# Placement of the early expert-table stages within the vector engine's schedule for iteration B-2

A Trainium2 kernel in raw Bass, reviewed for correctness before it was run.

## The reference

~~~python
import numpy as np
import jax
import jax.numpy as jnp
def _softmax(x, axis=-1):
    return jax.nn.softmax(x, axis=axis)
def _gelu(x):
    return jax.nn.gelu(x, approximate=True)
def _silu(x):
    return jax.nn.silu(x)
def _sigmoid(x):
    return jax.nn.sigmoid(x)
def _layernorm(x, axis=-1, eps=1e-05):
    m = jnp.mean(x, axis=axis, keepdims=True)
    v = jnp.var(x, axis=axis, keepdims=True)
    return (x - m) / jnp.sqrt(v + eps)
def _scatter_add(tgt, idx, src, axis=0):
    return tgt.at[idx].add(src)
def _segment_sum(src, seg, n):
    return jax.ops.segment_sum(src, seg, n)
kernel_name = 'mk_xattn_ffn_d1_seqx_r4_f3a2e8'
def setup_inputs(seed: int=0):
    np.random.seed(seed)
    _w = jnp.asarray
    def _rec_inputs():
        import jax
        import jax.numpy as jnp
        _rk = jax.random.key(seed)
        x = 7.22e-05 + 1 * jax.random.normal(jax.random.fold_in(_rk, 1), (8, 256, 256), jnp.float32)
        _lenS = 256 - jax.random.randint(jax.random.fold_in(_rk, 7), (8,), 0, max(1, 256 // 4) + 1, jnp.int32)
        _lenS2 = 256 - jax.random.randint(jax.random.fold_in(_rk, 8), (8,), 0, max(1, 256 // 4) + 1, jnp.int32)
        _ctx_1024P = jax.random.normal(jax.random.fold_in(_rk, 11), (8, 16, 256), jnp.float32)
        _ctx_1024c = jax.random.dirichlet(jax.random.fold_in(_rk, 511), 0.3 * jnp.ones((16,), jnp.float32), (8, 256))
        _ctx_1024t = jnp.einsum('bsk,bkd->bsd', _ctx_1024c, _ctx_1024P)
        _ctx_1024t = _ctx_1024t * jax.lax.rsqrt(jnp.mean(jnp.square(_ctx_1024t)) + 1e-12) * 0.953939
        ctx_1024 = 4.13588e-05 + 0.999923 * (_ctx_1024t + 0.3 * jax.random.normal(jax.random.fold_in(_rk, 611), (8, 256, 256), jnp.float32))
        _validS = jnp.arange(256)[None, :] < _lenS[:, None]
        _validS2 = jnp.arange(256)[None, :] < _lenS2[:, None]
        _causal = jnp.tril(jnp.ones((256, 256), dtype=bool))
        mask_Bx1x1xS2_fk0 = jnp.where(jnp.broadcast_to(_validS2[:, None, None, :], (8, 1, 1, 256)), 0.0, 1.0).astype(jnp.float32)
        return (x, ctx_1024, mask_Bx1x1xS2_fk0)
    x, ctx_1024, mask_Bx1x1xS2_fk0 = _rec_inputs()
    def _L0_xattn_setup():
        import jax, jax.numpy as jnp
        import numpy as np
        NUM_HEADS = 16
        MODEL_DIM = 256
        DEPTH = MODEL_DIM // NUM_HEADS
        def _split_heads(x):
            B, S, _ = x.shape
            return x.reshape(B, S, NUM_HEADS, DEPTH).transpose(0, 2, 1, 3)
        key = jax.random.key(seed)
        ks = jax.random.split(key, 12)
        B, S, D = (4, 512, MODEL_DIM)
        scale = 1.0 / np.sqrt(D)
        inp = {'query': jax.random.normal(ks[0], (B, S, D), jnp.float32), 'key': jax.random.normal(ks[1], (B, S, D), jnp.float32), 'value': jax.random.normal(ks[2], (B, S, D), jnp.float32), 'mask': jax.random.randint(ks[3], (B, 1, 1, S), 0, 2).astype(jnp.float32), 'Wq': jax.random.normal(ks[4], (D, D), jnp.float32) * scale, 'bq': jnp.zeros((D,), jnp.float32), 'Wk': jax.random.normal(ks[5], (D, D), jnp.float32) * scale, 'bk': jnp.zeros((D,), jnp.float32), 'Wv': jax.random.normal(ks[6], (D, D), jnp.float32) * scale, 'bv': jnp.zeros((D,), jnp.float32), 'Wo': jax.random.normal(ks[7], (D, D), jnp.float32) * scale, 'bo': jnp.zeros((D,), jnp.float32)}
        return inp
    _L0_xattn_all = _L0_xattn_setup()
    _L0_xattn_in = {k: v for k, v in _L0_xattn_all.items() if k in ('Wq', 'bq', 'Wk', 'bk', 'Wv', 'bv', 'Wo', 'bo')}
    del _L0_xattn_all
    def _L0_ffn_setup():
        import jax, jax.numpy as jnp
        import numpy as np
        N_EMBD = 256
        N_EXP = 8
        TOP_K = 2
        CAPACITY = 1024
        D_FF = 3 * N_EMBD
        key = jax.random.key(seed)
        k1, k2, k3, k4 = jax.random.split(key, 4)
        x = jax.random.normal(k1, (8, 512, N_EMBD), dtype=jnp.float32)
        w_gate = jax.random.normal(k2, (N_EMBD, N_EXP), dtype=jnp.float32) * 0.02
        c_fc = jax.random.normal(k3, (N_EXP, N_EMBD, D_FF), dtype=jnp.float32) * 0.02
        c_proj = jax.random.normal(k4, (N_EXP, D_FF // 2, N_EMBD), dtype=jnp.float32) * 0.02
        return {'x': x, 'w_gate': w_gate, 'c_fc': c_fc, 'c_proj': c_proj}
    _L0_ffn_all = _L0_ffn_setup()
    _L0_ffn_in = {k: v for k, v in _L0_ffn_all.items() if k in ('w_gate', 'c_fc', 'c_proj')}
    del _L0_ffn_all
    return {'x': x, 'ctx_1024': ctx_1024, 'mask_Bx1x1xS2_fk0': mask_Bx1x1xS2_fk0, 'L0_xattn_Wq': _L0_xattn_in['Wq'], 'L0_xattn_bq': _L0_xattn_in['bq'], 'L0_xattn_Wk': _L0_xattn_in['Wk'], 'L0_xattn_bk': _L0_xattn_in['bk'], 'L0_xattn_Wv': _L0_xattn_in['Wv'], 'L0_xattn_bv': _L0_xattn_in['bv'], 'L0_xattn_Wo': _L0_xattn_in['Wo'], 'L0_xattn_bo': _L0_xattn_in['bo'], 'L0_ffn_w_gate': _L0_ffn_in['w_gate'], 'L0_ffn_c_fc': _L0_ffn_in['c_fc'], 'L0_ffn_c_proj': _L0_ffn_in['c_proj']}
def reference(x, ctx_1024, mask_Bx1x1xS2_fk0, L0_xattn_Wq, L0_xattn_bq, L0_xattn_Wk, L0_xattn_bk, L0_xattn_Wv, L0_xattn_bv, L0_xattn_Wo, L0_xattn_bo, L0_ffn_w_gate, L0_ffn_c_fc, L0_ffn_c_proj):
    import jax
    import jax.numpy as jnp
    def _L0_xattn_ref(query, key, value, mask, Wq, bq, Wk, bk, Wv, bv, Wo, bo):
        import jax, jax.numpy as jnp
        import numpy as np
        NUM_HEADS = 16
        MODEL_DIM = 256
        DEPTH = MODEL_DIM // NUM_HEADS
        def _split_heads(x):
            B, S, _ = x.shape
            return x.reshape(B, S, NUM_HEADS, DEPTH).transpose(0, 2, 1, 3)
        q = _split_heads(query @ Wq + bq)
        k = _split_heads(key @ Wk + bk)
        v = _split_heads(value @ Wv + bv)
        logits = jnp.einsum('bhqd,bhkd->bhqk', q, k) / jnp.sqrt(jnp.float32(DEPTH))
        logits = logits + mask * -1000000000.0
        attn = jax.nn.softmax(logits, axis=-1)
        ctx = jnp.einsum('bhqk,bhkd->bhqd', attn, v)
        B, H, Sq, d = ctx.shape
        concat = ctx.transpose(0, 2, 1, 3).reshape(B, Sq, H * d)
        return concat @ Wo + bo
    def _L0_ffn_ref(x, w_gate, c_fc, c_proj):
        import jax, jax.numpy as jnp
        import numpy as np
        N_EMBD = 256
        N_EXP = 8
        TOP_K = 2
        CAPACITY = 1024
        D_FF = 3 * N_EMBD
        B, T, d = x.shape
        N = B * T
        xf = x.reshape(N, d)
        scores = jax.nn.softmax(xf @ w_gate, axis=-1)
        weights, idx = jax.lax.top_k(scores, TOP_K)
        flat_e = idx.reshape(-1)
        tok = jnp.repeat(jnp.arange(N), TOP_K)
        oh = jax.nn.one_hot(flat_e, N_EXP, dtype=jnp.int32)
        pos = (jnp.cumsum(oh, axis=0) * oh).sum(-1) - 1
        valid = pos < CAPACITY
        pos_c = jnp.where(valid, pos, 0)
        vmask = valid.astype(x.dtype)[:, None]
        exp_x = jnp.zeros((N_EXP, CAPACITY, d), x.dtype)
        exp_x = exp_x.at[flat_e, pos_c].add(xf[tok] * vmask)
        h = jnp.einsum('ecd,edf->ecf', exp_x, c_fc)
        a, g = jnp.split(h, 2, axis=-1)
        h = jax.nn.silu(a) * g
        exp_out = jnp.einsum('ecf,efd->ecd', h, c_proj)
        gathered = exp_out[flat_e, pos_c]
        w = weights.reshape(-1)[:, None] * vmask
        out = (gathered * w).reshape(N, TOP_K, d).sum(axis=1)
        return out.reshape(B, T, d)
    x = x + _L0_xattn_ref(_layernorm(x, axis=-1), ctx_1024, ctx_1024, mask_Bx1x1xS2_fk0, L0_xattn_Wq, L0_xattn_bq, L0_xattn_Wk, L0_xattn_bk, L0_xattn_Wv, L0_xattn_bv, L0_xattn_Wo, L0_xattn_bo)
    x = x + _L0_ffn_ref(_layernorm(x, axis=-1), L0_ffn_w_gate, L0_ffn_c_fc, L0_ffn_c_proj)
    return x
_drawn_inputs = setup_inputs
def setup_inputs(seed=0):
    import zlib
    import numpy as np
    out = dict(_drawn_inputs(seed))
    spreads = {'L0_xattn_bq': (0.0, 0.386),
     'L0_xattn_bk': (0.0, 0.8),
     'L0_xattn_bv': (0.0, 0.1),
     'L0_xattn_bo': (0.0, 0.1)}
    factors = {'L0_ffn_w_gate': 8.0, 'L0_ffn_c_fc': 8.0, 'L0_ffn_c_proj': 8.0}
    for name, (base, spread) in spreads.items():
        noise = np.random.default_rng([zlib.crc32(name.encode()), seed]).standard_normal(out[name].shape)
        drawn = base * np.exp(spread * noise) if base else spread * noise
        out[name] = jnp.asarray(drawn.astype(out[name].dtype))
    for name, factor in factors.items():
        out[name] = (out[name] * factor).astype(out[name].dtype)
    return out
~~~

## The kernel before

This version deadlocked:

~~~text
DeadlockException: Deadlock detected!
simulate(): machine quiescent with 42 timeline(s) still parked — deadlock:
  core 0 I-1289: parked on SemWait { wait: SyncWait { sync_type: semaphore, id: 191, ant_name: Some("slot_ready"), wait_mode: sem_ge_imm, wait_value: Some(5), wait_reg: None }, receive_overhead_ns: 8 }
  core 0 I-2191: parked on SemWait { wait: SyncWait { sync_type: semaphore, id: 168, ant_name: Some("st_ready"), wait_mode: sem_ge_imm, wait_value: Some(101), wait_reg: None }, receive_overhead_ns: 4 }
  core 0 I-325: parked on SemWait { wait: SyncWait { sync_type: semaphore, id: 173, ant_name: Some("xmid_ready"), wait_mode: sem_ge_imm, wait_value: Some(6), wait_reg: None }, receive_overhead_ns: 0 }
  core 0 I-3861: parked on DeviceAcquire { device: Engine { engine: PE, component: WAIT_STAGE }, role: OTHER, parts: DeviceParts { mask: 65535, mode: 0 } }
  core 0 I-3861: parked on SemWait { wait: SyncWait { sync_type: semaphore, id: 199, ant_name: Some("cnt_read"), wait_mode: sem_ge_imm, wait_value: Some(1), wait_reg: None }, receive_overhead_ns: 29 }
  core 0 I-3862: parked on DeviceAcquire { device: Engine { engine: PE, component: WAIT_STAGE }, role: OTHER, parts: DeviceParts { mask: 65535, mode: 0 } }
  core 0 I-3864: parked on DeviceAcquire { device: Engine { engine: PE, component: WAIT_STAGE }, role: OTHER, parts: DeviceParts { mask: 65535, mode: 0 } }
[cut]
~~~

Parts that the change does not touch are left out, as marked.

~~~python
from contextlib import ExitStack
import numpy as np
import concourse.bass as bass
from concourse import mybir
F32 = mybir.dt.float32
BF16 = mybir.dt.bfloat16
U32 = mybir.dt.uint32
I32 = mybir.dt.int32
ALU = mybir.AluOpType
ACT = mybir.ActivationFunctionType
AX = mybir.AxisListType
P = 128
B, S, D, H = 8, 256, 256, 16
DH = D // H
E, TOPK, CAP = 8, 2, 1024
FF = 384
NT = B * S // P
TB = S // P
KC = D // P
FC = FF // P
UNITS = 16
NPROB = 6
QUAD = 4
EPS = 1e-5
MASK_BIG = -1e9
RW = D + 2
PAD_TOK = B * S
REGION = CAP + P
XROWS = E * REGION + 3 * P
SLOT_LOST = 1 << 17
MAXPAIR = (B * S * TOPK // P + E - 1 + 1) // 2
MAXBLK = 2 * MAXPAIR + 2
LATE = 4
AHEAD = 12
KNOWN = B - 3
PEELED = AHEAD
RESTBLK = MAXBLK - AHEAD
MATCH_K = (0, 1, 0)
MATCH_Q = (1, 0, 0)
ROWS3 = 3 * DH
KQ_LOADS = 9
R_MASK = 6 * DH
R_MAX = R_MASK + 3
R_END = R_MAX + 3
AT = {
    "CT": 0, "K": 1, "XT": 5, "Q": 7, "second K": 9, "second Q": 10,
    "second K of the first": 2, "second Q of the first": 8, "start of 1": 7, "lead": 7, "lead of 2": 4,
    "NM0": 11, "NM1": 2, "PF": 3, "V": 4, "WO": 6, "X2": 12, "LG": 13, "BO": 12,
    "values": 5,
    "copy rows": 12, "gate exps": 15,
    "split 0": 9, "split 1": 0, "product 0": 13, "product 1": 2, "turn": 3, "slots": 5,
    "residual": 7, "stats2": 8, "stats1": 11, "normalize2": 10, "choice": 14, "counted": 15,
    "gates": 1, "bias": 11,
    "counts": 1, "first full": 4, "first taken": 6, "first experts": 11, "first table": 12,
    "rows 0": 1, "rows 1": 3, "up 0": 8, "hidden a": 10, "hidden g": 13,
}
LAST_MISC = {0: [("PF", B - 3)], 1: [("NM1", B - 1)], 6: [("WO", B - 2)]}
GATES = 4
TAIL_MISC = [("X2", B - 2), ("WO", B - 1), ("LG", B - 2), ("X2", B - 1), ("PF", B - 2),
             ("LG", B - 1), ("PF", B - 1), ("CNT", B)]
MISC_PLAN = (("PF", -2), ("NM1", 0), ("WO", -1), ("V", 1), ("NM0", 1), ("X2", -1), ("LG", -1))
PROJECTION = ("CT", "XT", "Q", "K")
UNREAD = {(B - 3, 9): 0, (B - 3, 11): 1, (B - 2, 0): 2, (B - 2, 9): 3, (B - 2, 11): 4}
ITERATIONS = range(-2, B)
def projected(it):
    if it == -2:
        return (0, 1)
    return (it + 2,) if 0 <= it < B - 2 else ()
def start_unit(n):
    if n < 2:
        return UNITS * -2 + n * AT["start of 1"]
    return UNITS * (n - 2) - (AT["lead of 2"] if n == 2 else AT["lead"])
def projected_at(it, unit, after):
    return [n for n in range(B) if start_unit(n) + after == UNITS * it + unit]
def second_at(it, unit, kind):
    return ([n for n in projected_at(it, unit, AT[kind + " of the first"]) if n < 2] +
            [n for n in projected_at(it, unit, AT[kind]) if n >= 2])
def misc_at(it, unit):
    if it == B - 1:
        return LAST_MISC.get(unit, [])
    pieces = [(kind, n) for kind in PROJECTION for n in projected_at(it, unit, AT[kind])]
    if it == 0 and unit == AT["BO"]:
        pieces.append(("BO", 0))
    if (it, unit) == (B - 2, AT["counts"]):
        pieces.append(("CNT", KNOWN))
    if (it, unit) in UNREAD:
        pieces.append(("UNREAD", UNREAD[it, unit]))
    return pieces + [(kind, it + rel) for kind, rel in MISC_PLAN if unit == AT[kind] and 0 <= it + rel]
MISC_ORDER = [piece for it in ITERATIONS for u in range(UNITS) for piece in misc_at(it, u)] + TAIL_MISC
MISC_NO = {piece: k for k, piece in enumerate(MISC_ORDER)}
def by_chunk(ap):
    return ap.rearrange("p (c t) -> p c t", c=KC)
def later(t, least):
    return not isinstance(t, int) or t >= least
def gate_place(t, u):
    return t % GATES if not later(t, PEELED - 1) else u
def two_banks(t):
    return later(t, 5)
def program(nc, x, ctx_in, mask, Wq, bq, Wk, bk, Wv, bv, Wo, bo, w_gate, c_fc, c_proj, out):
    x_t = x.rearrange("b (t p) d -> b p t d", p=P)
    c_t = ctx_in.rearrange("b (t p) d -> b p t d", p=P)
    out_rows = out.rearrange("b s d -> (b s) d")
    out_t = out.rearrange("b (t p) d -> b p t d", p=P)
    slots = nc.dram_tensor("slots", (XROWS, RW), F32, kind="Internal").ap()
    mparts_d = nc.dram_tensor("mparts_d", (B, 3, S), BF16, kind="Internal").ap()
    kparts_d = [nc.dram_tensor(f"kparts_d{i}", (KC, P, 3, S), BF16, kind="Internal").ap() for i in range(2)]
    qparts_d = [nc.dram_tensor(f"qparts_d{i}", (KC, P, 3, S), BF16, kind="Internal").ap() for i in range(2)]
    with ExitStack() as es:
        def sb(name, shape, dt=F32):
            return es.enter_context(nc.sbuf_tensor(name, shape, dt))
        def sem(name):
            return es.enter_context(nc.semaphore(name))
        bank = [es.enter_context(nc.psum_tensor(f"bank{i}", [P, 512], F32)) for i in range(8)]
        MXB, STB, AVB, MISC = bank[0:2], bank[2:4], bank[4:6], bank[6:8]
        X = sb("X", [P, NT, D])
        CX = sb("CX", [P, (3 * TB + 2 * TB) * D])
        C = CX[:, 0:3 * TB * D].rearrange("p (s d) -> p s d", d=D)
        XN = CX[:, 3 * TB * D:].rearrange("p (q t d) -> p q t d", q=2, t=TB)
        wq = sb("wq", [P, KC, D]); wk = sb("wk", [P, KC, D]); wv = sb("wv", [P, KC, D])
        wo = sb("wo", [P, 2, D])
        wg = sb("wg", [P, KC, E])
        wf = sb("wf", [P, E * KC * 2 * FF])
        QS = wf[:, (E - LATE) * KC * 2 * FF:].bitcast(BF16).rearrange("p (r h s) -> p r h s", r=3, h=H)
        QLAST = CX[:, 0:H * S // 2].bitcast(BF16).rearrange("p (h s) -> p h s", h=H)
        def query_rows(n):
            return QLAST if n == B - 1 else QS[:, n % 3]
        wp = sb("wp", [P, E * FC * D])
        bvc = sb("bvc", [P, 2]); bvm = sb("bvm", [P, 2, P])
        bqc = sb("bqc", [P, KC]); bq4 = sb("bq4", [P, KC]); bkc = sb("bkc", [P, KC])
        bob = sb("bob", [P, D])
        ident = sb("ident", [P, P]); identb = sb("identb", [P, P], BF16)
        before = sb("before", [P, P]); ones = sb("ones", [P, P])
        beforeb = sb("beforeb", [P, P], BF16); onesb = sb("onesb", [P, P], BF16)
        mhalf = sb("mhalf", [P, TB])
        iota_i = sb("iota_i", [P, 256], I32)
        expert_no = sb("expert_no", [P, E]); blk_lim = sb("blk_lim", [P, E, E]); tri = sb("tri", [P, E, E])
        blk_no = sb("blk_no", [P, RESTBLK]); pair_lim = sb("pair_lim", [P, RESTBLK // 2])
        tok_no = sb("tok_no", [P, NT], U32)
        pad_row = sb("pad_row", [P, RW])
        bn1 = sb("bn1", [P, TB, 6]); mv1 = sb("mv1", [P, B, TB, 2]); rs1 = sb("rs1", [P, B, TB])
        bn2 = sb("bn2", [P, TB, 6]); mv2 = sb("mv2", [P, 2, TB, 2]); rs2 = sb("rs2", [P, 2, TB])
        CTt = sb("CTt", [P, 2, KC, S]); XTt = sb("XTt", [P, 2, KC, S])
        KF = sb("KF", [P, 2, KC * S]); QF = sb("QF", [P, 2, KC * S])
        KREST = sb("KREST", [P, KC * S]); QREST = sb("QREST", [P, KC * S])
        KP = sb("KP", [P, KC, 3, S], BF16); QP = sb("QP", [P, KC, 3, S], BF16)
        KS = sb("KS", [P, 3, H, S], BF16)
        VA = sb("VA", [P, 2, TB, H, 32])
        PR = sb("PR", [P, NPROB, 512])
        NEG = sb("NEG", [P, 2, TB, H]); NR = sb("NR", [P, TB, 8])
        NMS = sb("NMS", [P, 2, TB, 3, 8], BF16); NMT = sb("NMT", [24, 2, S], BF16)
        AVT = sb("AVT", [P, 16, 32])
        RSUM = sb("RSUM", [P, 16]); AVN = sb("AVN", [P, 16, 2, DH])
        ON = sb("ON", [P, 512])
        R = sb("R", [P, 2, TB, TOPK, RW])
        X2T = sb("X2T", [P, KC, S])
        ls = sb("ls", [P, TB, E]); ex = sb("ex", [P, TB, E])
        sm = sb("sm", [P, TB]); rsm = sb("rsm", [P, TB])
        top = sb("top", [P, TB, 8]); topi = sb("topi", [P, TB, 8], U32); topf = sb("topf", [P, TB, TOPK])
        oh = sb("oh", [P, TB, TOPK, E]); sel = sb("sel", [P, 2, TB, E], BF16)
        chosen = sb("chosen", [P, B + 1, TB, E], BF16)
        ohp = sb("ohp", [P, TB, TOPK, E]); pos = sb("pos", [P, TB, TOPK])
        lost = sb("lost", [P, TB, TOPK]); slotf = sb("slotf", [P, TB, TOPK])
        slot = sb("slot", [P, 2, TB, TOPK], U32)
        cnt = sb("cnt", [P, E]); cmp8 = sb("cmp8", [P, E, E]); nblk = sb("nblk", [P, E])
        cum8 = sb("cum8", [P, E, E]); incl = sb("incl", [P, E])
        full = sb("full", [P, E]); before8 = sb("before8", [P, E]); taken = sb("taken", [P, E + 1])
        taken_incl = sb("taken_incl", [P, E]); taken_excl = sb("taken_excl", [P, E]); more = sb("more", [P, E]); weight8 = sb("weight8", [P, E])
        bexp = sb("bexp", [P, RESTBLK]); bex = sb("bex", [P, RESTBLK]); bcl = sb("bcl", [P, RESTBLK])
        btmp = sb("btmp", [P, RESTBLK]); btmp2 = sb("btmp2", [P, RESTBLK])
        pcmp = sb("pcmp", [P, RESTBLK // 2]); pcnt = sb("pcnt", [P, 1])
        pad_at = sb("pad_at", [P, E], I32)
        table = sb("table", [P, 4, MAXBLK], I32); other16 = sb("other16", [P, MAXBLK]); npairs = sb("npairs", [P, 2], I32)
        XG = sb("XG", [P, 2, D])
        GG = sb("GG", [P, GATES, 2])
        LESPACE = KP[:].rearrange("p c j t -> p (c j t)").bitcast(F32)
        LE, LEB = LESPACE[:, 0:RESTBLK * E], LESPACE[:, RESTBLK * E:2 * RESTBLK * E]
        MASKBUF = PR[0:B, 0:3, 0:S]
        mparts = R[:].rearrange("p q t k w -> p (q t k w)")[0:B, 0:3 * S // 2].bitcast(BF16).rearrange("p (j s) -> p j s", j=3)
        maskrow, mres, mres2 = MASKBUF[:, 0, :], MASKBUF[:, 1, :], MASKBUF[:, 2, :]
        le = LE.rearrange("p (b e) -> p b e", e=E)
        leb = LEB.rearrange("p (b e) -> p b e", e=E)
        def down_bank(t, u):
            return MISC[0] if u == 1 and two_banks(t) else bank[1]
        def hidden_bank(t, u, g):
            return bank[4 - 2 * u + g] if later(t, 1) else bank[1 - g]
        XTG = XN[:, 1].rearrange("p u (k t) -> p u k t", k=KC)
        UP = [KS[:, i].rearrange("p h s -> p (h s)").bitcast(F32)[:, 0:KC * 2 * FF] for i in (2, 0)]
        SG, HM = KF[:, :, 0:FF], QF[:, :, 0:FF]
        Y = CTt[:, :, 0, :]
        x_in = [sem(f"x_in{n}") for n in range(B)]
        c_in = [sem(f"c_in{n}") for n in range(B)]
        wk_in = sem("wk_in"); wv_in = sem("wv_in"); bob_in = sem("bob_in"); ones_in = sem("ones_in"); wq_in = sem("wq_in"); wrest_in = sem("wrest_in"); mask_in = sem("mask_in")
        slots_padded = sem("slots_padded"); pad_at_ready = sem("pad_at_ready")
        const_step = sem("const_step")
        dve_const = sem("dve_const")
        dve_step = sem("dve_step")
        qs_ones = sem("qs_ones"); va_ones = sem("va_ones")
        mask_split = sem("mask_split"); mask_out = sem("mask_out")
        stats1 = sem("stats1"); bq4_ready = sem("bq4_ready")
        var1_ready = sem("var1_ready"); xn_ready = sem("xn_ready"); xb_ready = sem("xb_ready")
        misc_ready = sem("misc_ready")
        ct_ready = sem("ct_ready"); xt_ready = sem("xt_ready")
        kf_ready = sem("kf_ready"); qf_ready = sem("qf_ready"); v_ready = sem("v_ready")
        bvm_ready = sem("bvm_ready"); bias_ready = sem("bias_ready")
        kp0_ready = sem("kp0_ready"); qp0_ready = sem("qp0_ready")
        krest_ready = sem("krest_ready"); qrest_ready = sem("qrest_ready")
        kp1_ready = sem("kp1_ready"); qp1_ready = sem("qp1_ready")
        kp_ready = sem("kp_ready"); qp_ready = sem("qp_ready")
        kd_out = [sem(f"kd_out{i}") for i in range(2)]
        qd_out = [sem(f"qd_out{i}") for i in range(2)]
        kq_in = [sem(f"kq_in{i}") for i in range(3)]
        mx_ready = sem("mx_ready"); mx_reduced = sem("mx_reduced")
        neg_split = [sem("neg_split0"), sem("neg_split1")]
        nmt_ready = [sem("nmt_ready0"), sem("nmt_ready1")]
        nm_in = [sem("nm_in0"), sem("nm_in1")]
        st_ready = sem("st_ready"); exp_done = sem("exp_done"); av_done = sem("av_done")
        av_taken = sem("av_taken"); norm_done = sem("norm_done")
        xmid_ready = sem("xmid_ready"); out_stored = [sem("known_out_stored"), sem("rest_out_stored")]
        stats2 = sem("stats2"); rs1_ready = sem("rs1_ready"); rs2_ready = sem("rs2_ready")
        var2_ready = sem("var2_ready"); rows_ready = sem("rows_ready"); rows_copied = sem("rows_copied")
        x2t_ready = sem("x2t_ready"); lg_ready = sem("lg_ready"); ls_ready = sem("ls_ready")
        ex_warm = sem("ex_warm"); ex_ready = sem("ex_ready"); sel_ready = sem("sel_ready"); chosen_ready = sem("chosen_ready"); gates_ready = sem("gates_ready")
        pos_read = sem("pos_read"); slot_ready = sem("slot_ready"); scattered = [sem("scattered0"), sem("scattered1")]
        we_in = sem("we_in"); numbers_ready = sem("numbers_ready")
        table_ready = sem("table_ready"); ahead_ready = sem("ahead_ready"); rest_ready = sem("rest_ready"); cnt_read = sem("cnt_read")
        xg_in = [sem("xg_in0"), sem("xg_in1")]
        gg_in = [sem("gg_in0"), sem("gg_in1")]
        tx_ready = sem("tx_ready"); txe_ready = sem("txe_ready")
        up_ready = sem("up_ready")
        ha_ready = sem("ha_ready"); h_ready = sem("h_ready"); sg_ready = sem("sg_ready"); hm_ready = sem("hm_ready")
        y_ready = sem("y_ready"); ys_ready = sem("ys_ready"); added = [sem("added0"), sem("added1")]
        EVACUATED = {"CT": ct_ready, "XT": xt_ready, "K": kf_ready, "Q": qf_ready, "V": v_ready,
                     "NM0": nmt_ready[0], "NM1": nmt_ready[1], "WO": xmid_ready, "X2": x2t_ready,
                     "LG": lg_ready, "BO": bias_ready, "CNT": cnt_read, "PF": pos_read}
        def misc_bank(kind, n):
            return MISC[MISC_NO[kind, n] % 2]
        def wait_misc(eng, kind, n):
            eng.wait_ge(misc_ready, MISC_NO[kind, n] + 1)
        CONST_IDENT = 2
        CONST_ALL = 14
        DVE_CONSTS = 10
        def normalize1(eng, n):
            q = n % 2
            eng.wait_ge(rs1_ready, n + 1)
            if n >= 1:
                eng.wait_ge(xn_ready, TB * n)
            if n >= 2:
                wait_misc(eng, "XT", n - 2)
            for t in range(TB):
                eng.tensor_scalar(XN[:, q, t, :], X[:, TB * n + t, :], mv1[:, n, t, 0:1], rs1[:, n, t:t + 1],
                                  ALU.subtract, ALU.mult).then_inc(xn_ready, 1)
        def first_rest(eng, n, full, parts, rest, first_ready, rest_ready, done):
            q = n % 2
            eng.wait_ge(first_ready, n + 1)
            if n >= 1:
                eng.wait_ge(done, n)
            eng.tensor_tensor(by_chunk(rest[:]), by_chunk(full[:, q, :]), parts[:, :, 0, :], ALU.subtract).then_inc(rest_ready, 1)
        def last_part(eng, n, parts, rest, second_ready, done):
            eng.wait_ge(second_ready, n + 1)
# ... lines 260 to 281 left out
        def _(sp):
# ... lines 283 to 395 left out
            def load_block(t, u):
                row = sp.value_load(table[0:1, 0, bass.ds(t, 1)], min_val=0, max_val=XROWS - P)
                if later(t, 2):
                    sp.wait_ge(tx_ready, t - 1)
                sp.dma_start(XG[:, u, :], slots[bass.ds(row, P), 0:D]).then_inc(xg_in[u], 16)
            def load_gates(t, u):
                row = sp.value_load(table[0:1, 0, bass.ds(t, 1)], min_val=0, max_val=XROWS - P)
                if later(t, PEELED - 1):
                    sp.wait_ge(added[u], (t - u) * 8)
# ... lines 405 to 445 left out
        def _(pool):
# ... lines 447 to 540 left out
            def add_block(t, u):
                if not later(t, 3):
                    others = (t + 1) // 2 * 16
                else:
                    others = pool.value_load(table[0:1, 3, bass.ds(t, 1)], min_val=16, max_val=16 * MAXPAIR)
                pool.wait_ge(ys_ready, t + 1)
                if later(t, 2):
# ... lines 548 to 571 left out
        def _(act):
# ... lines 573 to 660 left out
            def copy_up(t, u):
                if later(t, 2):
                    act.wait_ge(h_ready, t - 1)
                act.reg_load(up_at, table[0:1, 1, bass.ds(t, 1)])
                off = act.snap(up_at, min_val=0, max_val=(E - 1) * KC * 2 * FF)
                act.activation(UP[u][:], wf[:, bass.ds(off, KC * 2 * FF)], ACT.Copy).then_inc(up_ready, 1)
# ... lines 667 to 706 left out
        def _(pe):
# ... lines 708 to 860 left out
            def load_down_at(t, u):
                pe.reg_load(down_at[u], table[0:1, 2, bass.ds(t, 1)])
            def hidden_half(t, u, g):
                for c in range(FC):
# ... lines 865 to 954 left out
        def _(dve):
# ... lines 956 to 1098 left out
            def route_slots(n):
# ... lines 1100 to 1108 left out
                dve.tensor_tensor(slot[:, q], slotf[:], lost[:], ALU.add).then_inc(slot_ready, 1)
            def running(dst, counts):
                link(dve.tensor_tensor(cum8[:], tri[:], counts.unsqueeze(1).broadcast_to([P, E, E]), ALU.mult))
                link(dve.tensor_reduce(dst, cum8[:], AX.X, ALU.add))
            def blocks_experts(incl, weight, n):
# ... lines 1114 to 1118 left out
                link(dve.tensor_reduce(bex[:, 0:n], leb[:, 0:n], AX.X, ALU.add))
            def blocks_table(first, n, extra, done):
                b = blk_no[:, 0:n]
                link(dve.scalar_tensor_tensor(out=btmp[:, 0:n], in0=bexp[:, 0:n], scalar=float(REGION // P), in1=b,
# ... lines 1123 to 1127 left out
                link(dve.tensor_scalar(bcl[:, 0:n], bexp[:, 0:n], float(E - 1), None, ALU.min))
                link(dve.tensor_scalar(table[:, 0, first:first + n], at, float(P), None, ALU.mult))
                link(dve.tensor_scalar(table[:, 1, first:first + n], bcl[:, 0:n], float(KC * 2 * FF), None, ALU.mult))
                link(dve.memset(btmp2[:, 0:1], 0.0))
                link(dve.tensor_tensor(btmp2[:, 1:n], bcl[:, 1:n], bcl[:, 0:n - 1], ALU.is_equal))
                link(dve.scalar_tensor_tensor(out=table[:, 3, first:first + n], in0=btmp2[:, 0:n], scalar=-16.0,
                                              in1=other16[:, first:first + n], op0=ALU.mult, op1=ALU.add))
                dve.tensor_scalar(table[:, 2, first:first + n], bcl[:, 0:n], float(FC * D), None, ALU.mult).then_inc(done, 1)
            def ahead_full():
                link(dve.memset(taken[:], 0.0))
                wait_misc(dve, "CNT", KNOWN)
                dve.tensor_scalar(cnt[:], misc_bank("CNT", KNOWN)[:, 0:E], float(CAP), float(1 - P), ALU.min, ALU.add).then_inc(cnt_read, 1)
                dve.wait_ge(cnt_read, 1)
                link(dve.tensor_tensor(cmp8[:], cnt[:].unsqueeze(2).broadcast_to([P, E, E]), blk_lim[:], ALU.is_gt))
                link(dve.tensor_reduce(full[:], cmp8[:], AX.X, ALU.add))
            def ahead_taken():
                running(incl[:], full[:])
                link(dve.tensor_tensor(before8[:], incl[:], full[:], ALU.subtract))
                link(dve.tensor_scalar(taken_incl[:], incl[:], float(AHEAD), None, ALU.min))
                link(dve.tensor_scalar(taken_excl[:], before8[:], float(AHEAD), None, ALU.min))
                link(dve.tensor_tensor(taken[:, 0:E], taken_incl[:], taken_excl[:], ALU.subtract))
            def rest_counts():
                wait_misc(dve, "CNT", B)
# ... lines 1151 to 1154 left out
                link(dve.tensor_reduce(nblk[:], cmp8[:], AX.X, ALU.add))
                link(dve.tensor_tensor(full[:], nblk[:], taken[:, 0:E], ALU.subtract))
                running(incl[:], full[:])
                link(dve.tensor_tensor(more[:], taken[:, 1:E + 1], taken[:, 0:E], ALU.subtract))
                link(dve.tensor_tensor(weight8[:], full[:], more[:], ALU.subtract))
            def rest_experts():
                blocks_experts(incl[:], weight8[:], RESTBLK)
            def rest_table():
                blocks_table(AHEAD, RESTBLK, taken[:, 0:1], rest_ready)
            def rest_pairs():
                dve.wait_ge(rest_ready, 1)
# ... lines 1166 to 1170 left out
            for it in ITERATIONS[:-1]:
                for u in range(UNITS):
# ... lines 1173 to 1202 left out
                    if u == AT["counted"] and 0 <= it - 1:
                        route_counted(it - 1)
                    if u == AT["first full"] and it == B - 2:
                        ahead_full()
                    if u == AT["first taken"] and it == B - 2:
                        ahead_taken()
                    if u == AT["first experts"] and it == B - 2:
                        blocks_experts(taken_incl[:], taken[:, 0:E], AHEAD)
                    if u == AT["first table"] and it == B - 2:
                        blocks_table(0, AHEAD, None, ahead_ready)
            def rows_copy(t, u):
# ... lines 1214 to 1285 left out
INPUTS = ["x", "ctx_1024", "mask_Bx1x1xS2_fk0", "L0_xattn_Wq", "L0_xattn_bq", "L0_xattn_Wk", "L0_xattn_bk",
          "L0_xattn_Wv", "L0_xattn_bv", "L0_xattn_Wo", "L0_xattn_bo", "L0_ffn_w_gate", "L0_ffn_c_fc", "L0_ffn_c_proj"]
def kernel(**inputs):
# ... lines 1289 to 1292 left out
    for name in INPUTS:
        a = np.ascontiguousarray(inputs[name])
        arrays[f"in_{name}"] = a
        args.append(nc.dram_tensor(f"in_{name}", a.shape, mybir.dt.from_np(a.dtype), kind="ExternalInput").ap())
    out = nc.dram_tensor("out_0", (B, S, D), F32, kind="ExternalOutput").ap()
# ... lines 1298 to 1301 left out
~~~

## The change

The kernel builds the table for its first twelve expert blocks from the routing counts of the first five images, while attention for the later images is still running. The change moves the four vector-engine stages of that work (full blocks, blocks taken, block experts, block table) to earlier units of iteration B-2. The count in the shared PSUM bank is then read in the same unit in which the tensor engine produces it, so the bank is free for the piece two places later. The later stages are spread over units with room for them.

~~~diff
--- before.py
+++ after.py
@@ -50,9 +50,9 @@
     "copy rows": 12, "gate exps": 15,
     "split 0": 9, "split 1": 0, "product 0": 13, "product 1": 2, "turn": 3, "slots": 5,
     "residual": 7, "stats2": 8, "stats1": 11, "normalize2": 10, "choice": 14, "counted": 15,
     "gates": 1, "bias": 11,
-    "counts": 1, "first full": 4, "first taken": 6, "first experts": 11, "first table": 12,
+    "counts": 1, "first full": 1, "first taken": 4, "first experts": 6, "first table": 11,
     "rows 0": 1, "rows 1": 3, "up 0": 8, "hidden a": 10, "hidden g": 13,
 }
 LAST_MISC = {0: [("PF", B - 3)], 1: [("NM1", B - 1)], 6: [("WO", B - 2)]}
 GATES = 4
~~~

## The check

The check is the build for the chip, then a run in the instruction-level simulator with its race detector on. The run must end, and the outputs must be finite and agree with the reference within bounds. The ways it can end:

A. it passes
B. a data race: two accesses to the same memory (SBUF, PSUM or DRAM) that nothing orders, a PSUM bank conflict among them
C. a semaphore race: a wait that different increments can meet, or an increment or clear that is not ordered with a wait and can change what the wait sees
D. deadlock or hang: instructions wait on each other for ever, whether the build finds the cycle, the simulator stops, or the run times out
E. NaN or inf turns up in an output or on the way
F. wrong values: finite, but they differ from the reference by more than the check allows
G. a read of memory that was never written or still holds another tile's data, or an access out of bounds
H. the build refuses the kernel: no space, an operand or instruction that the hardware rules do not allow, or a check of the builder such as low-precision accumulation
I. the chip stops the program with an error

## The review, before the run

**Bank hand-over, the main risk.** `misc_bank` alternates two banks by `MISC_NO[kind, n] % 2`, so a piece needs the piece two places earlier to have been read. With B = 8, `misc_at(6, u)` gives UNREAD 2 (u0), CNT 5 (u1), NM1 6 (u2), PF 4 (u3), V 7 (u4), WO 5 (u6), UNREAD 3 (u9), UNREAD 4 then NM0 7 (u11), X2 5 (u12), LG 5 (u13). PF 4 reuses CNT 5's bank and waits for `cnt_read >= 1`. That matches the parked PE instruction I-3861.

The old DVE code raised `cnt_read` at the end of unit 4. PE stopped in unit 3, so any DVE work in units 3 or 4 that needs later PE output closes a cycle. The ACT wait `st_ready >= 101` fits: 100 = 6·16 + 4, so score unit 4 was never produced.

Now `ahead_full()` runs at the end of DVE unit 1. It waits for CNT from PE unit 1, and PE needs the answer only in unit 3.

**Can CNT itself wait on later DVE work?** Its bank predecessor is LG 4, made in (5,13) and consumed around `choice`, unit 14. Its data come from `route_counted(4)` at (5,15). Both precede DVE (6,1). The old run passed CNT and NM1 before parking, so their producers exist.

**Can DVE fail to reach the end of (6,1)?** That would need DVE unit 1 to depend on PE work after the unit-3 PF. Other placements bound the lead: WO in PE unit 6 reuses PF's bank, which DVE reads in `slots`, unit 5. That pattern already ran in earlier iterations. So DVE unit 5 needs nothing after the WO in PE unit 6, and unit 1 should have a similar bound. The omitted loop body, lines 1173 to 1202, prevents a line-by-line proof.

**Later pieces.** V 7 waits for NM1 6. WO 5 waits for PF 4, read at DVE (6,5). `ahead_taken` at unit 4 has no external wait, so it cannot hold that up. PF 5 follows X2 5, and NM1 7 follows LG 5. No new cycle appears.

**Aliased scratch, the least trusted place after the waits.** `LESPACE = KP[:]...` puts `le` and `leb` over the key parts, and `blocks_experts` now writes them at (6,6) instead of (6,11). The last key image is 7: `start_unit(7)` = 73, K at 74, second K at 82 = (5,2). KP must then go out to DRAM and return through `kq_in` before PE forms the maxima of image 7.

NM0 7 at unit 11 needs heads 0 to 7, apparently one head per unit, so head 0 is due by about unit 3. By unit 6 DVE should already have waited on an `mx_ready` that follows the KP transfer. The ordering is transitive, and the lines that show it are partly hidden.

**DVE temporaries.** Stage order stays full, taken, experts, table. `full`, `taken_incl`, `taken`, `bex` and `bexp` pass between these stages. `route_slots` between them shows separate names (`slotf`, `lost`, `slot`). `link` or the `cnt_read` wait covers same-engine dependencies; the Trainium skill's VectorE page says that the DRAIN after each op does not make a same-engine read-after-write safe.

**PSUM collision.** CNT is read from one bank while NM1 goes to the other. The reuse by PF is held by `cnt_read`. The PSUM page's rule on two engines in one bank and quadrant is respected.

**Counts.** `cnt_read` is raised once, here. `ahead_ready` is still raised once, one unit earlier, and its waiters are unaffected.

**Values.** Five images give 2560 assignments over eight experts. Without clipping, the full blocks number at least (2560 − 8·127)/128 = 12.06, hence 13. With clipping, one expert holds at most 1280, and two clipped experts alone give 16. `AHEAD = 12` is covered. Table shapes and dtypes are unchanged; MAXBLK = 42 and RESTBLK = 30, so the two scratch arrays use 480 of KP's 768 floats.

**Residual risk.** The earlier version stopped in iteration 6, so that run does not show the last iteration, the peeled blocks or the tail completing.

Chances: A 0.70, B 0.07, C 0.01, D 0.12, E 0.01, F 0.05, G 0.02, H 0.01, I 0.01.

Forecast: A

## The result

The version passed the check. It also gave the right result on a Trainium2 chip.

## Why

**The bank hand-over.** `misc_bank` picks a bank by `MISC_NO[kind, n] % 2`. With B = 8, `misc_at(6, u)` gives UNREAD 2 in unit 0, CNT 5 in unit 1, NM1 6 in unit 2 and PF 4 in unit 3. PF 4 is the second piece after CNT 5, so it takes the same bank. `EVACUATED` gives `"CNT": cnt_read`, and `ahead_full` raises that semaphore when it reads the bank.

**What the earlier run decides.** Before the change, PE held PF 4 in unit 3, while the DVE increment it needed stood in unit 4 of the same iteration. The report shows I-3861 on PE parked on `cnt_read` at 1. The other printed waits agree. `route_slots` raises `slot_ready` once per image, so the wait for 5 is for image 4, whose positions come from PF 4. `st_ready` at 101 fits score unit 4 of iteration 6, and `xmid_ready` at 6 fits WO 5 in unit 6, if each is raised once per unit or image.

For a closed cycle, DVE must have been stopped before the end of its unit 4 by a wait that needs, directly or through another engine, work that PE issues at or after PF 4. DVE's own parked instruction is cut from the report, so that half is inferred.

**Why the new place holds.** In code order, CNT is in PE unit 1, its reader is in DVE unit 1, and the PE piece that needs the bank is in unit 3. DVE waits with `wait_misc(dve, "CNT", KNOWN)`. CNT's own predecessor in that bank is LG 4 from (5,13), and image 4 is counted by `route_counted(it - 1)` at (5,15). Both come before DVE reaches (6,1).

**The later pieces.** V 7 follows NM1 6 and WO 5 follows PF 4, which is read at `"slots": 5`. `ahead_taken` shows no wait on another engine, so its new place in unit 4 adds no cross-engine wait.

**Scratch over the key parts.** `LESPACE` lies over `KP`, and `blocks_experts` now writes it in unit 6 instead of 11. The last image's second K starts at unit count 73 + 9 = 82, which is (5,2). The last part of the split and the transfer follow it. The run with the race detector on found no unordered access, but the exact wait that orders KP's last reader before unit 6 is not in the printed lines. The arrays fit: 2 · 30 · 8 = 480 floats of 768.

**Order and values.** The stages remain full, taken, experts, table, and pass `full`, `taken_incl`, `taken`, `bexp` and `bex` in that order. `ahead_ready` is still raised by `blocks_table(0, AHEAD, None, ahead_ready)`, now one unit earlier. `AHEAD = 12` is unchanged and tight. One expert with all 1280 tokens gives 8 blocks after the cap, and the other seven then give at least 4.

**Slips that would break it.** The shown one is reading CNT in unit 4. Two others are not run. `"first taken"` before `"first full"` would compute from a `full` not yet filled. `"first experts"` moved before the last transfer out of KP could overwrite keys in flight, unless a wait in the left-out lines holds it back.

**Not settled.** Four entries moved together, and no run moves `"first full"` alone. The cycle shown points to that entry, and nothing shows that the other three were needed. Whether units 2 or 3 would also have worked is not run.

## On a chip

The version also gave the right result on a Trainium2 chip, so for this input the values do not rest on the simulator alone. A single result does not show that engine timing can never line up badly. The Trainium skill's PSUM page says that two engines on one bank and quadrant are not arbitrated and collide, so the CNT bank's safety on any run rests on the semaphore waits (`misc_ready` before the read, `cnt_read` before the reuse) and not on the units being far apart.

## The review in hindsight

The review was right. The deciding step was counting the pieces of iteration 6 and finding "PF 4 reuses CNT 5's bank and waits for `cnt_read >= 1`. That matches the parked PE instruction I-3861." It then placed the new reader in DVE unit 1, before PE unit 3, and checked that CNT's predecessors come earlier still.

The comparison with WO and PF was sound. In iteration 5 the order is PF 3, V 6, WO 4, so a similar hand-over had already worked with the reader in unit 5 and the next piece in unit 6.

One real flaw, without effect on the forecast, is in the check of `AHEAD`. It treats no clipping and "two clipped experts alone give 16", but does not count the blocks when just one expert is clipped. That is the tightest case: 8 blocks plus at least 4 from 1280 assignments over seven experts, so at least 12, which is exactly `AHEAD`.

## What to carry to other kernels

When two engines walk the same unit schedule and hand over alternating banks, list the pieces in issue order and write three places for each bank: the piece, its reader, and the next piece in that bank. A reader scheduled in a later unit than the next piece is a candidate for a deadlock, as with CNT read in unit 4 and PF issued in unit 3. When moving such a reader earlier, also check that its producer's own inputs come before the new place, and that any scratch laid over another buffer is free by then.
